# A change to a kernel

A Trainium2 kernel in raw Bass for eight cores. Each change is traced through the code before it is run; then its result is given, and at the end why.

## The inputs

From the reference program:

~~~python
kernel_name = 'mk_adj_preln_d4_adj_r2_31f38f'
~~~

The reference program's inputs, by name, type and shape, before any split over the cores:

~~~text
x: float32 [8, 1024, 64]
adj: float32 [1024, 1024]
L0_gnn_H: float32 [1024, 64]
L0_gnn_W: float32 [64, 64]
L0_gnn_W_ind: float32 [64, 64]
L0_gnn_a_node: float32 [64]
L0_gnn_a_gn: float32 [64]
L0_gnn_a_ge: float32 [64]
L0_gnn_fcW: float32 [64, 128]
L0_gnn_fcb: float32 [128]
L0_gnn_av: float32 [128]
L1_gnn_intervention_value: float32 [1, 64]
L1_gnn_W1: float32 [64, 128]
L1_gnn_b1: float32 [64]
L1_gnn_W2: float32 [64, 64]
L1_gnn_b2: float32 [64]
L2_gnn_Wh: float32 [8, 64, 128]
L2_gnn_bh: float32 [8, 128]
L2_gnn_W_out: float32 [1024, 64]
L2_gnn_b_out: float32 [64]
L3_gnn_W: float32 [64, 64]
~~~

## The kernel

This version passes the check below. Parts that the changes do not touch are left out, as marked.

~~~python
from contextlib import ExitStack
import numpy as np
import concourse.bass as bass
from concourse import mybir
B, N, F = 8, 1024, 64
E = 64
P = 128
T = N // P
TT = T // 2
HALF = N // 2
HEADS, HID = 8, 128
EPS = 1e-5
# ... lines 13 to 17 left out
ROWS = P // HEADS
GROUPS = N // ROWS
BLOCKS = GROUPS // 2
QUADS = 2
CAP = 64
COLS = QUADS * CAP
EACH = ROWS // TT
OCTS = BLOCKS // 8
# ... lines 26 to 36 left out
W1_COLS = dict(w1a=P, w1b=P, w2=P, w2t=P, w3t=P, b1=1, b2=1, b2_row=F, iv=F, b_out=F,
               wh_t=HEADS * P, wh=HEADS * HID, w_out=HEADS * F, bh=HEADS)
class Steps:
    def __init__(self, eng, sem):
        self.eng, self.sem, self.n = eng, sem, 0
    def did(self, ins):
        ins.then_inc(self.sem, 1)
        self.n += 1
    def wait(self):
        self.eng.wait_ge(self.sem, self.n)
# ... lines 47 to 55 left out
def half(par):
    return slice(par * F, (par + 1) * F)
def gnn_stack(nc, x, adj_t, adj_n, w0, w1, out):
    life = ExitStack()
    in_use = []
    def sb(name, shape, dt=fp32, scope=life):
        return scope.enter_context(nc.sbuf_tensor(name, shape, dt))
# ... lines 63 to 65 left out
    def sems(prefix, names):
        return {n: sem(f"{prefix}_{n}") for n in names.split()}
# ... lines 68 to 71 left out
    with life:
        ps = life.enter_context(nc.psum_tensor("ps", [P, 8, HALF], fp32))
        bank = [ps[:, i, :] for i in range(8)]
# ... lines 75 to 78 left out
        ident = sb("ident", [P, P])
        eps_col = sb("eps_col", [P, 1])
        one_col = sb("one_col", [P, 1])
        ones = sb("ones", [P, P])
# ... lines 83 to 87 left out
        adj16 = sb("adj16", [P, T, N], bf16)
        adjT = sb("adjT", [P, T, N])
        r2 = sb("r2", [P, T, F])
# ... lines 91 to 93 left out
        dinv = sb("dinv", [P, T])
        late = [adj16[:, i, :].bitcast(fp32) for i in range(T)]
        x3, hn3, z3, own3, res = (a.rearrange("p (t f) -> p t f", f=F) for a in late[:5])
        hT3, o3 = late[5:7]
        odd_n = sb("odd_n", [P, T])
# ... lines 99 to 104 stand in the diff
            return col[:, :].unsqueeze(2).to_broadcast([P, T, F])
        LN = "added stats var centred rooted inverse normal transposed ready"
        def ln_vector(eng, s, n=0, added=0, adds=(), between=None, to=xs, hn=hn, counted=0):
            for i, (tiles, rows, arrived) in enumerate(adds or [(slice(0, T), None, None)] * (n >= counted)):
                if arrived is not None:
                    eng.wait_ge(*arrived)
                if rows is not None:
                    nc.vector.tensor_tensor(to[:, tiles, :], xs[:, tiles, :], rows, ALU.add).then_inc(s["added"], 1)
                    eng.wait_ge(s["added"], added + i + 1)
                for t in range(tiles.start, tiles.stop):
                    nc.vector.bn_stats(ln_six[:, t, :], to[:, t, :]).then_inc(s["stats"], 1)
            if n >= counted:
                eng.wait_ge(s["stats"], (n + 1 - counted) * T)
# ... lines 118 to 134 left out
        def ln_scalar(eng, s, n=0):
# ... lines 136 to 149 left out
        def ln_tensor(eng, s, b, n=0, hn=hn):
# ... lines 151 to 155 left out
        def ln_transposed(eng, s, b, n=0, hT=hT):
            eng.wait_ge(s["transposed"], n + 1)
            nc.scalar.activation(hT[:, :], bank[b], ACT.Copy).then_inc(s["ready"], 1)
        def other_entries(eng, junk, q, done):
            if q >= 2:
                eng.wait_ge(done, q - 1)
            nc.vector.scalar_tensor_tensor(junk[:, q % 2, :], adjT[:, q, :], 0.0, adjT[:, q, :], ALU.not_equal,
                                           ALU.not_equal, accum_out=odd_n[:, q:q + 1]).then_inc(done, 1)
# ... lines 164 to 201 left out
        deg4, rdegT, indT, gT, mixT, cT, m1 = (sb(n, [P, HALF], scope=l0) for n in
# ... lines 203 to 208 left out
        CHUNK = 2
        x_in, w0a_in, w0_in, w1_in = (sem(n) for n in ("x_in", "w0a_in", "w0_in", "w1_in"))
        adj_in = [sem(f"adj_in{i}") for i in range(T // CHUNK)]
        k_ = sems("l0", "const zero zeroed ones own_v mask_t count mask_x ranks rank_out counted cnt_out slots_chosen weights "
                        "proj proj_s "
                        "s none_t none_n mask_n alpha_max top_p top_row top_n top_v alpha_exp alpha_t alpha_ts agg agg_out agg_exp g_f "
# ... lines 215 to 221 stand in the diff
        def slot_sums(part, par):
            b = bank[4] if par == 0 else bank[(3, 6)[part]]
# ... lines 224 to 227 left out
        def columns_of(tt):
            return slice(tt * P, (tt + 1) * P)
# ... lines 230 to 238 left out
        def more_tensor(eng):
            for i in range(E - SLOTS):
                eng.wait_ge(m_["chosen"], i + 1)
# ... lines 242 to 246 left out
                mm.then_inc(m_["gathered"], 1)
# ... lines 248 to 253 left out
        def more_vector(eng):
# ... lines 255 to 257 left out
            for i in range(E - SLOTS):
                k = SLOTS + i
                nc.vector.tensor_scalar(selx[:, :], rank[:, :], float(k + 1), None, ALU.is_equal)\
                    .then_inc(m_["chosen"], 1)
                eng.wait_ge(m_["gathered"], i + 1)
# ... lines 263 to 283 left out
                for par in range(2):
                    nc.vector.scalar_tensor_tensor(of_half(xz[:, :, :], par), of_half(xd[:, :, :], par), 1.0,
                                                   got_more(par)[:, :, 0:F], ALU.add, ALU.add).then_inc(m_["z"], 1)
# ... lines 287 to 294 left out
        with nc.Block() as block:
            @block.sync
            def _(eng):
# ... lines 298 to 300 left out
                for i in range(T // CHUNK):
                    s = slice(i * CHUNK, (i + 1) * CHUNK)
                    eng.dma_start(adjT[:, s, :], adj_t[:, s, :]).then_inc(adj_in[i], 16)
                eng.dma_start(w1_s[:, :], w1).then_inc(w1_in, 16)
# ... lines 305 to 307 left out
            def _(eng):
                nc.gpsimd.memset(ident[:, :], 0.0).then_inc(k_["zero"], 1)
                nc.gpsimd.memset(ones[:, :], 1.0).then_inc(k_["ones"], 1)
                nc.gpsimd.memset(eps_col[:, :], EPS).then_inc(k_["const"], 1)
                eng.wait_ge(k_["zero"], 1)
                eng.affine_select(out=ident[:, :], in_=ident[:, :], compare_op=ALU.not_equal, fill=1.0,
                                  base=0, pattern=[[-1, P]], channel_multiplier=1).then_inc(k_["const"], 1)
# ... lines 315 to 318 left out
                for mask in (tri, tri2, ones2):
                    nc.gpsimd.memset(mask[:, :], 1.0).then_inc(k_["zero"], 1)
                eng.wait_ge(k_["zero"], 4)
                for mask in (tri, tri2):
                    eng.affine_select(out=mask[:, :], in_=mask[:, :], compare_op=ALU.is_ge, fill=0.0,
                                      base=0, pattern=[[1, P]], channel_multiplier=-1).then_inc(k_["zeroed"], 1)
                eng.affine_select(out=ones2[:, 0:E], in_=ones2[:, 0:E], compare_op=ALU.is_ge, fill=0.0,
                                  base=E - 1, pattern=[[0, E]], channel_multiplier=-1).then_inc(k_["zeroed"], 1)
                eng.wait_ge(k_["zeroed"], 2)
                for mask in (tri2, ones2):
                    eng.affine_select(out=mask[:, E:P], in_=mask[:, E:P], compare_op=ALU.is_ge, fill=0.0,
                                      base=-E, pattern=[[0, E]], channel_multiplier=1).then_inc(k_["const"], 1)
# ... lines 331 to 340 left out
                nc.gpsimd.tensor_scalar(NN[:, :, :], NN[:, :, :], NEG_EDGE, None, ALU.add).then_inc(k_["none_n"], 1)
                eng.wait_ge(k_["beta"], 1)
                def blend(t):
                    eng.wait_ge(k_["diff"], t + 1)
                    nc.gpsimd.tensor_tensor(dd[:, t % RING, :, :], dd[:, t % RING, :, :],
                                            beta[:, t, :].unsqueeze(2).to_broadcast([P, SLOTS, F]), ALU.mult)\
                        .then_inc(k_["blended"], 1)
                def weigh(t):
                    eng.wait_ge(k_["wgt"], 1)
                    eng.wait_ge(k_["elu"], t + 1)
                    nc.gpsimd.tensor_tensor(ee[:, t, :, :], ee[:, t, :, :],
                                            wgt[:, t, :].unsqueeze(2).to_broadcast([P, SLOTS, F]), ALU.mult)\
# ... lines 353 to 361 stand in the diff
                    blend(t)
                    weigh(t - 2)
# ... lines 364 to 367 left out
            def _(eng):
                def unread(n):
                    for _ in range(n):
                        nc.tensor.matmul(bank[7][:, 0:P], ones[:, :], ones[:, :], start=True, stop=True)
                eng.wait_ge(k_["ones"], 1)
                unread(18)
                eng.wait_ge(k_["const"], FIRST_CONST)
                ln_tensor(eng, ln0, 4)
                unread(3)
# ... lines 377 to 379 left out
                eng.wait_ge(w0a_in, 16)
                for tt in range(TT):
# ... lines 382 to 387 stand in the diff
                eng.wait_ge(k_["mask_t"], 1)
                nc.tensor.matmul(bank[6], ones2[:, :], MT[:, :], start=True, stop=True).then_inc(k_["count"], 1)
# ... lines 390 to 394 left out
                for i, mask in enumerate((MT, MX)):
                    for tt in range(TT):
                        mm = nc.tensor.matmul(bank[4][:, i * T + 2 * tt:i * T + 2 * tt + 2], mask[:, columns_of(tt)],
                                              ones2[:, 0:P:E], start=True, stop=True)
                mm.then_inc(k_["counted"], 1)
                def degrees(i):
                    eng.wait_ge(adj_in[i], 16)
                    for a in range(CHUNK):
                        for par in range(2):
                            at = (2 * a + par) * 32
                            mm = nc.tensor.matmul(bank[5][at:at + 32, :], ones[:, 0:32],
                                                  adjT[:, CHUNK * i + a, par * HALF:(par + 1) * HALF],
                                                  start=i == 0, stop=i == T // CHUNK - 1)
                    if i == T // CHUNK - 1:
                        mm.then_inc(k_["deg"], 1)
                def neighbours(q):
                    if q % CHUNK == 0:
                        eng.wait_ge(adj_in[q // CHUNK], 16)
# ... lines 413 to 424 stand in the diff
                    tt, par = divmod(j, 2)
                    for d in range(2):
# ... lines 427 to 437 stand in the diff
                            for par in range(2):
                                mm = nc.tensor.matmul(slot_sums(part, par)[:, tt, k, :], sel[half(par), k, columns_of(tt)],
                                                      G[half(par), :, F + part], start=True, stop=True)
                    return mm
                def gathered(t):
                    tt, par = divmod(t, 2)
                    if t >= 2:
                        eng.wait_ge(k_["z"], t - 1)
                    for k in range(SLOTS):
                        dst = bank[2 * par + k // 5][:, k % 5 * F:(k % 5 + 1) * F]
                        for j in range(3):
                            mm = nc.tensor.matmul(dst, sel[half(par), k, columns_of(tt)], G[half(par), j, 0:F],
                                                  start=j == 0, stop=j == 2)
                    mm.then_inc(k_["gathered"], 1)
# ... lines 452 to 456 left out
                nc.tensor.transpose(bank[6][0:F, 0:P], he[:, :], ident[:, :]).then_inc(k_["heT_p"], 1)
# ... lines 458 to 463 left out
                gathered(1)
                need = more_flag(eng)
                eng.wait_ge(k_["tanh"], 1)
                nc.tensor.matmul(bank[6][:, 2 * P:2 * P + E], c["av"], th_e[:, 0:E], start=True, stop=True)
# ... lines 468 to 488 stand in the diff
                    mm = nc.tensor.matmul(bank[5][half(par), columns_of(tt)], rdeg[:, j:j + 1].to_broadcast([P, F]),
# ... lines 490 to 496 stand in the diff
                        eng.wait_ge(k_["gT"], tt - 1)
                    eng.wait_ge(k_["weighed"], 2 * tt + 2)
                    b = bank[(6, 5)[tt % 2]]
                    for k in range(SLOTS + 1):
                        for par in range(2):
                            t = 2 * tt + par
                            rows = ee[:, t, k, :] if k < SLOTS else extra[:, t, :]
                            mm = nc.tensor.matmul(b[half(par), 0:P], rows, ident[:, :], start=k == 0, stop=k == SLOTS)
# ... lines 505 to 509 left out
                eng.wait_ge(k_["ind_out"], 1)
                for par in range(2):
                    nc.tensor.matmul(bank[(4, 7)[par]], c["fc"][:, par * P:(par + 1) * P], indT[:, :],
                                     start=True, stop=True).then_inc(k_["ind_pre"], 1)
# ... lines 514 to 516 left out
                def before_mix(tt):
                    eng.wait_ge(k_["gT"], tt + 1)
                    if tt >= 1:
                        eng.wait_ge(k_["tanh_g"], tt)
                    for par in range(2):
                        mm = nc.tensor.matmul(bank[7][:, columns_of(par)], c["fc"][:, par * P:(par + 1) * P],
                                              gT[:, columns_of(tt)], start=True, stop=True)
                    mm.then_inc(k_["pre"], 1)
                def difference(tt):
                    eng.wait_ge(k_["tanh_g"], tt + 1)
                    if tt >= 1:
                        eng.wait_ge(k_["dif_tanh"], tt)
                    for par in range(2):
                        mm = nc.tensor.matmul(bank[4][half(par), columns_of(tt)], c["av"][:, 0:F], th_g[:, par, :],
                                              start=False, stop=True, skip_group_check=True)
# ... lines 532 to 538 stand in the diff
                for par in range(2):
                    nc.tensor.matmul(bank[4][half(par), :], nav[:, :], th_i[:, par, :], start=True, stop=False,
                                     skip_group_check=True)
                before_mix(1)
# ... lines 543 to 557 stand in the diff
                eng.wait_ge(k_["const"], FIRST_CONST)
                ln_scalar(eng, ln0)
                nc.scalar.preload_act_table(ACT.Exp)
# ... lines 561 to 573 left out
                eng.wait_ge(k_["top_v"], 1)
# ... lines 575 to 581 left out
                nc.scalar.activation(heT[:, :], bank[6][0:F, 0:P], ACT.Copy).then_inc(k_["heT_v"], 1)
# ... lines 583 to 587 left out
                def slot_exp(t):
                    eng.wait_ge(k_["z"], t + 1)
                    nc.scalar.activation(ee[:, t, :, :], zz[:, t % RING, :, :], ACT.Exp, bias=neg_one[:, :])\
# ... lines 591 to 602 stand in the diff
                if_more(eng, need, more_scalar)
                eng.wait_ge(k_["rdeg_p"], 1)
                nc.scalar.activation(rdegT[:, :], bank[5], ACT.Copy).then_inc(k_["rdeg_s"], 1)
                slot_exp(3)
                slot_exp(4)
                def group_out(tt):
                    eng.wait_ge(k_["summed"], tt + 1)
                    nc.scalar.activation(gT[:, columns_of(tt)], bank[(6, 5)[tt % 2]][:, 0:P], ACT.Identity,
                                         bias=neg_one[:, :]).then_inc(k_["gT"], 1)
                def group_tanh(tt):
                    eng.wait_ge(k_["pre"], tt + 1)
                    if tt >= 1:
                        eng.wait_ge(k_["dif"], tt)
                    nc.scalar.activation(th_g[:, :, :].rearrange("p a n -> p (a n)"), bank[7][:, 0:2 * P], ACT.Tanh,
                                         bias=c["fcb"]).then_inc(k_["tanh_g"], 1)
                def share(tt):
                    eng.wait_ge(k_["dif"], tt + 1)
                    nc.scalar.activation(cT[:, columns_of(tt)], bank[4][:, columns_of(tt)], ACT.Tanh, scale=0.5)\
                        .then_inc(k_["dif_tanh"], 1)
                group_out(0)
                for par in range(2):
                    eng.wait_ge(k_["ind_pre"], par + 1)
                    nc.scalar.activation(th_i[:, par, :], bank[(4, 7)[par]], ACT.Tanh, bias=c["fcb"])\
                        .then_inc(k_["ind_tanh"], 1)
# ... lines 627 to 642 left out
            def _(eng):
# ... lines 644 to 670 left out
                nc.vector.tensor_reduce(mrow[0:1, :, :], bank[5][0:1, 0:P].rearrange("p (a e) -> p e a", a=2).unsqueeze(1)
                                        .to_broadcast([1, 2, E, 2]), X, ALU.max).then_inc(k_["top_row"], 1)
# ... lines 673 to 676 left out
                nc.vector.tensor_copy(namax[:, :], bank[5][:, P:P + 1]).then_inc(k_["top_v"], 1)
                eng.wait_ge(k_["mask_x"], 1)
                eng.wait_ge(k_["ranks"], 1)
                nc.vector.tensor_tensor(rank[:, :], bank[7], MX[:, :], ALU.mult).then_inc(k_["rank_out"], 1)
                eng.wait_ge(k_["rank_out"], 1)
# ... lines 682 to 735 left out
                def diff(t):
                    eng.wait_ge(k_["gathered"], t + 1)
                    if t >= RING:
                        eng.wait_ge(k_["z"], t - RING + 1)
                    nc.vector.tensor_tensor(
                        by_bank(dd, t % RING), hW[:, t, 0:F].unsqueeze(1).unsqueeze(1).to_broadcast([P, 2, 5, F]),
                        slots_of(t), ALU.subtract).then_inc(k_["diff"], 1)
                def shifted(t):
                    eng.wait_ge(k_["blended"], t + 1)
                    if t >= RING:
                        eng.wait_ge(k_["elu"], t - RING + 1)
                    nc.vector.scalar_tensor_tensor(by_bank(zz, t % RING), by_bank(dd, t % RING), 1.0, slots_of(t),
                                                   ALU.add, ALU.add).then_inc(k_["z"], 1)
                def linear(t):
                    eng.wait_ge(k_["elu_exp"], t + 1)
# ... lines 751 to 759 stand in the diff
                eng.wait_ge(k_["none_n"], 1)
                eng.wait_ge(k_["se"], 1)
                nc.vector.tensor_tensor(sc[:, :, :], NN[:, :, :],
                                        bank[6][:, 2 * P:2 * P + E].unsqueeze(1).to_broadcast([P, T, E]),
                                        ALU.min).then_inc(k_["scored"], 1)
                st.did(nc.vector.tensor_copy(aggx[:, F + 1:F + 2], bank[6][:, 3 * P:3 * P + 1]))
                shifted(0)
# ... lines 767 to 792 left out
                def apart(tt):
                    cols = columns_of(tt)
                    eng.wait_ge(k_["gT"], tt + 1)
                    st.did(nc.vector.tensor_tensor(m1[:, cols], indT[:, cols], gT[:, cols], ALU.subtract))
                def group_mix(tt):
                    cols = columns_of(tt)
                    eng.wait_ge(k_["dif_tanh"], tt + 1)
                    st.wait()
                    st.did(nc.vector.scalar_tensor_tensor(m1[:, cols], cT[:, cols], -1.0, m1[:, cols], ALU.add, ALU.mult))
                    st.wait()
                    nc.vector.scalar_tensor_tensor(mixT[:, cols], m1[:, cols], -0.5, gT[:, cols], ALU.mult, ALU.add)\
                        .then_inc(k_["mixed"], 1)
# ... lines 805 to 811 stand in the diff
                def degree_inverse():
                    eng.wait_ge(k_["deg_t"], 1)
                    got = bank[5].rearrange("p (t j a r) -> p t j a r", t=TT, j=2, a=2)[:, :, :, :, 0]
                    to = deg[:, :].rearrange("p (t a) -> p t a", a=2)
                    st.did(nc.vector.tensor_copy(to, got[:, :, 0, :]))
                    st.wait()
                    st.did(nc.vector.tensor_tensor(to, to, got[:, :, 1, :], ALU.add))
                    st.wait()
                    st.did(nc.vector.tensor_scalar(rdeg[:, :], deg[:, :], 1.0, None, ALU.max))
                    st.wait()
# ... lines 822 to 831 stand in the diff
                eng.wait_ge(k_["ind"], 1)
                eng.wait_ge(k_["rdeg_s"], 1)
                nc.vector.tensor_tensor(indT[:, :], bank[7], rdegT[:, :], ALU.mult).then_inc(k_["ind_out"], 1)
                linear(3)
                shifted(5)
                diff(6)
                linear(4)
                diff(7)
                shifted(6)
                linear(5)
                shifted(7)
                eng.wait_ge(k_["ind_out"], 1)
# ... lines 844 to 857 left out
                eng.wait_ge(k_["stats"], T)
        l0.close()
        retire_semaphores()
        l2 = ExitStack()
        OT = sb("OT", [P, HEADS, HALF], scope=l2)
        adjM = sb("adjM", [P, T, N], bf16, scope=l2)
        Sel = sb("Sel", [P, T * 2 * OCTS, CAP, 8], bf16, scope=l2)
        rep = sb("rep", [P, T, HEADS, ROWS], bf16, scope=l2)
        pos = sb("pos", [P, T * GROUPS], bf16, scope=l2)
        gsum = sb("gsum", [P, 1], scope=l2)
# ... lines 868 to 874 stand in the diff
        gsq = OT[:, 0, :]
        anyf = OT[:, 1, :].rearrange("p (q g) -> p q g", q=T)
# ... lines 877 to 900 stand in the diff
                    for tt in (2 * a, 2 * a + 1):
                        mm = nc.tensor.matmul(rows_in[a][:, tt % 2 * P:(tt % 2 + 1) * P], src[:, tt * P:(tt + 1) * P],
                                              weight, start=True, stop=True)
                    mm.then_inc(v_["vnat"], 1)
                def neighbour_sum(qs, a):
                    for q in qs:
                        for par in range(2):
                            at = par * HALF + a * HALF // 2
                            mm = nc.tensor.matmul(hid_in[a][half(par), :], hn[:, q, :], adjT[:, q, at:at + HALF // 2],
                                                  start=False, stop=q == T - 1, skip_group_check=True)
                    return mm
                for step in range(MAX_STEPS):
# ... lines 913 to 915 left out
                    else:
                        eng.wait_ge(v_["w12_out"], 3)
                        src, w_own, w_sum = hidT, w12[:, 0:P], w12[:, P:2 * P]
                    for a in range(2):
                        if step > 0:
                            eng.wait_ge(v_["hid_out"], 2 * (step - 1) + a + 1)
                        in_rows(src, w_sum, a)
                        nc.tensor.matmul(hid_in[a], w_own, src[:, a * HALF // 2:(a + 1) * HALF // 2],
                                         start=True, stop=False, skip_group_check=True)
# ... lines 925 to 930 stand in the diff
                                             start=quad == 0, stop=False, skip_group_check=True)
                            for back in range(1, TT):
                                mm = nc.tensor.matmul(bank[3][:, (q0 + back) * GROUPS:q1 * GROUPS], ones16[:, :],
                                                      anyb[:, q0:q1 - back, :], start=False, stop=quad == QUADS - 1 and back == TT - 1,
                                                      skip_group_check=True)
                        mm.then_inc(v_["pos"], 1)
                    for part in range(2):
                        eng.wait_ge(v_["v"], 2 * step + part + 1)
                        for a in range(2):
                            mm = neighbour_sum(range(part * TT, (part + 1) * TT), a)
                            if part == 1:
                                mm.then_inc(v_["hid"], 1)
                for a in range(2):
                    eng.wait_ge(v_["hid_out"], 2 * (MAX_STEPS - 1) + a + 1)
                    in_rows(hidT, w["w2t"], a)
            @block.scalar
# ... lines 947 to 961 stand in the diff
                    for q in range(3 * step, min(3 * step + 3, T)):
                        for par in range(2):
                            rows = adjT[:, q, par * HALF:(par + 1) * HALF]
                            nc.scalar.activation(adjM[:, q, par * HALF:(par + 1) * HALF]
                                                 .rearrange("p (b t r) -> p b t r", t=TT, b=BLOCKS),
                                                 rows.rearrange("p (t b r) -> p b t r", t=TT, b=BLOCKS), ACT.Identity,
                                                 bias=far_col[:, :], scale=FAR).then_inc(v_["mask"], 1)
                    eng.wait_ge(v_["w12_out"], 3)
                    for a in range(2):
                        eng.wait_ge(v_["hid"], 2 * step + a + 1)
                        nc.scalar.activation(hidT[:, a * HALF // 2:(a + 1) * HALF // 2], hid_in[a], ACT.Relu,
                                             bias=(b12 if step else w["b1"])[:, :]).then_inc(v_["hid_out"], 1)
            @block.gpsimd
            def _(eng):
                nc.gpsimd.memset(far_col[:, :], -FAR).then_inc(v_["far"], 1)
                nc.gpsimd.memset(ones16[:, :], 1.0).then_inc(v_["far"], 1)
                nc.gpsimd.memset(Gbd[:, :, :], 0.0).then_inc(v_["zero"], 1)
# ... lines 979 to 995 stand in the diff
                                            ALU.max, apply_absolute_value=True).then_inc(v_["any_"], 1)
                def v_out(step):
                    for a in range(2):
                        eng.wait_ge(v_["vnat"], 2 * step + a + 1)
                        got = rows_in[a].rearrange("p (t f) -> p t f", f=F)
                        to = hn[:, a * TT:(a + 1) * TT, :]
                        if step == 0:
                            nc.vector.tensor_copy(to, got).then_inc(v_["v"], 1)
                        else:
                            eng.wait_ge(v_["w12_out"], 3)
                            nc.vector.tensor_tensor(to, got, b12_row[:, :].unsqueeze(1).to_broadcast([P, TT, F]),
                                                    ALU.add).then_inc(v_["v"], 1)
# ... lines 1008 to 1010 left out
                eng.wait_ge(v_["any_"], T)
                nc.vector.tensor_scalar(anyb[:, :, :], anyf[:, :, :], 0.0, None, ALU.is_gt).then_inc(v_["anyb"], 1)
                v_out(1)
                eng.wait_ge(v_["anyb"], 1)
                eng.wait_ge(v_["pos"], 1)
                nc.vector.tensor_tensor(pos[:, :], bank[3], anyb[:, :, :].rearrange("p q g -> p (q g)"), ALU.mult)\
                    .then_inc(v_["posm"], 1)
                eng.wait_ge(v_["posm"], 1)
                FIRST = 36
                def choose(ks):
                    for k in ks:
                        nc.vector.tensor_scalar(Sel[:, :, k, :], pos[:, :].rearrange("p (o b) -> p o b", b=8),
                                                float(k + 1), None, ALU.is_equal)\
                            .then_inc(v_["chosen"], 1)
# ... lines 1025 to 1027 left out
                nc.vector.tensor_tensor(xs[:, :, :], xs[:, :, :], w["b2_row"].unsqueeze(1).to_broadcast([P, T, F]),
                                        ALU.add).then_inc(v_["base"], 1)
                eng.wait_ge(v_["base"], 1)
        far = sb("far", [P, 2 * OCTS, QUADS, CAP, 2], bf16, scope=l2)
        p1, p2, p3 = (sb(n, [P, T, F], bf16, scope=l2) for n in ("p1", "p2", "p3"))
        xr = zT[:, :].rearrange("p (t f) -> p t f", f=F)
        Y = sb("Y", [P, BLOCKS, HEADS, TT, EACH], scope=l2)
# ... lines 1035 to 1042 left out
        q_ = sems("heads", "split1 rest split2 split3 y y_s y_v gathered xc_s xc_v far_p far_s far_v vt vt_s vt_v "
                           "scores top weights inverse normal turned turned_out values ot_s ot_v own odd_n")
        with ExitStack():
            @block.tensor
            def _(eng):
# ... lines 1048 to 1062 left out
                eng.wait_ge(v_["mask"], 2 * T)
                eng.wait_ge(v_["chosen"], CAP)
                for blk in range(OCTS):
                    distances(blk)
                eng.wait_ge(v_["dinv"], 1)
# ... lines 1068 to 1071 left out
                mm.then_inc(v_["dinv_p"], 1)
                ln_tensor(eng, ln, 6, 1)
                eng.wait_ge(ln["ready"], 2)
                eng.wait_ge(v_["g_out"], 2)
                for h in range(HEADS):
                    if h >= 4:
                        eng.wait_ge(q_["y_s"] if h % 2 == 0 else q_["y_v"], (h - 4) // 2 + 1)
                    if h == 1:
                        eng.wait_ge(v_["dinv_s"], 1)
# ... lines 1081 to 1086 left out
                def gathered(u):
                    o, quad = divmod(u, QUADS)
                    if u < 4:
                        eng.wait_ge(q_["far_s"] if u % 2 == 0 else q_["far_v"], u // 2 + 1)
                    elif u == 4:
                        eng.wait_ge(q_["y_s"], HEADS // 2)
                        eng.wait_ge(q_["y_v"], HEADS // 2)
                    for i in range(TT):
                        q = quad * TT + i
                        for j, part in enumerate((p1, p2, p3)):
                            for par in range(2):
                                g0 = (q * 2 + par) * OCTS + o
                                mm = nc.tensor.matmul(bank[u][half(par), :], part[:, q, :], Sel[:, g0, :, :],
                                                      start=i == 0 and j == 0, stop=i == TT - 1 and j == 2)
                    mm.then_inc(q_["gathered"], 1)
# ... lines 1102 to 1184 left out
            def _(eng):
# ... lines 1186 to 1246 left out
            def _(eng):
# ... lines 1248 to 1329 left out
        zf, z_nat, oT = taken(Y[:, :, :, :, :].rearrange("p b h t r -> p (b h t r)"), N, T * F, HALF)
        z_nat = z_nat.rearrange("p (t f) -> p t f", f=F)
# ... lines 1332 to 1335 left out
        h_ = sems("out", "own cat biased leaky joined z z_out zf z_nat z_natv scores masked own_top top weights turned "
                         "turned_s turned_v values oT back r2 worst bad flags inverse scaled adj")
# ... lines 1338 to 1356 left out
        def last_vector(eng, s, n, between=None):
# ... lines 1358 to 1366 left out
            nc.vector.tensor_tensor(own3[:, :, :], own3[:, :, :], x3[:, :, :], ALU.add).then_inc(s["base"], 1)
# ... lines 1368 to 1370 left out
            eng.wait_ge(v_["dinv_s"], 1)
            nc.vector.tensor_tensor(o3[:, :], bank[3], dinvT[:, :], ALU.mult).then_inc(s["scaled"], 1)
            eng.wait_ge(s["base"], 1)
            eng.wait_ge(s["back"], 1)
            nc.vector.tensor_tensor(late[4], late[3], bank[4], ALU.add).then_inc(s["sum"], 1)
# ... lines 1376 to 1383 left out
        with ExitStack():
            @block.sync
            def _(eng):
# ... lines 1387 to 1394 left out
            def _(eng):
# ... lines 1396 to 1417 left out
                transpose_back(bank[6], zT).then_inc(h_["z_nat"], 1)
# ... lines 1419 to 1436 left out
                def values(i, js):
                    eng.wait_ge(h_["turned_s"], 4 * i + 4)
                    eng.wait_ge(h_["turned_v"], 4 * i + 4)
                    eng.wait_ge(h_["z_natv"], 1)
# ... lines 1441 to 1458 left out
                nc.tensor.matmul(bank[0][0:1, 0:4], ones[:, 0:1], bad[:, :], start=True, stop=True)\
                    .then_inc(h_["bad"], 1)
# ... lines 1461 to 1466 stand in the diff
            def _(eng):
                for i in range(ITEMS):
# ... lines 1469 to 1475 left out
                nc.scalar.activation(zT[:, :], bank[7], ACT.Copy).then_inc(h_["z_out"], 1)
                for par in range(2):
                    nc.scalar.activation(zf[half(par), HALF:N], bank[7][half(1), :], ACT.Copy).then_inc(h_["zf"], 1)
                def weights(t):
# ... lines 1480 to 1482 left out
                    nc.scalar.activation(Po[:, t % 2, :], U[:, t % 2, :], ACT.Exp, bias=ntop[:, t:t + 1],
                                         accum_out=sum_o[:, t:t + 1]).then_inc(h_["weights"], 1)
                def turned(t):
                    eng.wait_ge(h_["turned"], t + 1)
                    nc.scalar.activation(PTo[:, t % 2, 0:4, t // 2, :], bank[4].rearrange("p (j n) -> p j n", j=4),
                                         ACT.Copy).then_inc(h_["turned_s"], 1)
# ... lines 1489 to 1496 left out
                nc.scalar.activation(oT, bank[7], ACT.Copy).then_inc(h_["oT"], 1)
# ... lines 1498 to 1500 left out
            def _(eng):
# ... lines 1502 to 1508 left out
                                                   ALU.mult, ALU.max).then_inc(h_["leaky"], 1)
                eng.wait_ge(h_["z_out"], 1)
# ... lines 1511 to 1517 stand in the diff
                        eng.wait_ge(h_["weights"], t - 1)
                    b = 2 * (t % 2)
                    nc.vector.memset(tick[:, :], 0.0).then_inc(h_["own_top"], 1)
                    eng.wait_ge(h_["own_top"], t + 1)
                    nc.vector.tensor_tensor_reduce(U[:, t % 2, :], ps[:, b:b + 2, :].rearrange("p a n -> p (a n)"),
                                                   adj16[:, t, :], 1.0, -3.0e38, ALU.mult, ALU.max,
# ... lines 1524 to 1531 left out
                eng.wait_ge(adj16_in, 16)
# ... lines 1533 to 1551 left out
                st.did(nc.vector.tensor_scalar(badrow[:, :], badrow[:, :], 1.0, None, ALU.min))
                st.wait()
                nc.vector.tensor_copy(flags[0:1, 1:2], badrow[:, :]).then_inc(h_["flags"], 1)
# ... lines 1555 to 1563 stand in the diff
                eng.wait_ge(h_["r2"], 1)
                def asked():
# ... lines 1566 to 1568 left out
        l2.close()
# ... lines 1570 to 1579 left out
        g_ = sems("any", "own adj hT y y_out scores shifted weights normal turned turned_out sum sum_out cat biased "
                         "leaky z z_out back zg back2 r2")
        d_ = sems("l4", L3)
        with ExitStack():
# ... lines 1584 to 1602 left out
            def attend_scalar(eng, i, dst):
                eng.wait_ge(g_["shifted"], i + 1)
# ... lines 1605 to 1611 left out
                nc.scalar.activation(dst, bank[4][0:F, 0:P], ACT.Copy).then_inc(g_["sum_out"], 1)
            def attend_vector(eng, st, i, t):
# ... lines 1614 to 1621 left out
                nc.vector.tensor_reduce(topg[:, :], Ug[:, :], X, ALU.max, negate=True).then_inc(g_["shifted"], 1)
# ... lines 1623 to 1627 left out
            def any_sync(eng):
                eng.wait_ge(h_["r2"], 1)
                eng.dma_start(adjF[:, :, :], adj_n).then_inc(g_["adj"], 16)
                eng.wait_ge(g_["adj"], 16)
                last_sync(eng, d_)
            def any_tensor(eng):
# ... lines 1634 to 1659 left out
                mm.then_inc(g_["back"], 1)
# ... lines 1661 to 1746 left out
        tt = min((k for k in range(TT) if used[g, k] < EACH), key=lambda k: (tile_load[a, k], k))
# ... lines 1748 to 1769 left out
def kernel(x, adj, L0_gnn_H, L0_gnn_W, L0_gnn_W_ind, L0_gnn_a_node, L0_gnn_a_gn, L0_gnn_a_ge, L0_gnn_fcW, L0_gnn_fcb,
# ... lines 1771 to 1782 left out
        np.repeat(np.asarray(L0_gnn_av).reshape(P, 1), P, axis=1), np.asarray(L0_gnn_fcb).reshape(P, 1)], 1)
    W1, W2, Wh, Wo = (np.asarray(a) for a in (L1_gnn_W1, L1_gnn_W2, L2_gnn_Wh, L2_gnn_W_out))
    wh_t = twice(np.transpose(Wh, (2, 0, 1)), axis=2).reshape(P, HEADS * P)
# ... lines 1786 to 1798 left out
~~~

## The check

Each version is built for the chip and then run in the instruction-level simulator with its race detector on. The run must end, and the outputs must be finite and agree with the reference within bounds. A version can fail by a data race, a semaphore race, a deadlock, NaN or inf, wrong values, a read of memory that it has not written, or a refusal by the build. The simulator fills memory that was never written with NaN and refuses most reads of bytes that still belong to an earlier tile.

## Change 1, to the kernel above

~~~diff
--- before.py
+++ after.py
@@ -99,6 +99,7 @@
         deg = sb("deg", [P, T])
         adj16_in = nc.alloc_semaphore(name="adj16_in")
         bad = sb("bad", [P, 4])
+        b2_rep = sb("b2_rep", [P, P])
         def flat(a):
             return a[:, :, :].rearrange("p t f -> p (t f)")
         def per_feature(col):
@@ -215,7 +216,7 @@
                         "he heT_p heT_v edge_z tanh se g_s small_g small_gv small_gexp beta sums_e small_s small_sv small_sexp "
                         "wgt scored cmax cmax_t flags "
                         "gathered diff blended z elu_exp elu weighed summed deg deg_out deg_t deg_n rdeg_p rdeg_s "
-                        "ind ind_out ind_pre ind_tanh gT pre tanh_g dif dif_tanh mixed back added stats")
+                        "b2 ind ind_out ind_pre ind_tanh gT pre tanh_g dif dif_tanh mixed back added stats")
         m_ = sems("more", "own chosen gathered small exp_small z exp_z done")
         ln0 = sems("ln0", LN)
         tile_order = [2 * tt + par for par in range(2) for tt in range(TT)]
@@ -353,9 +354,6 @@
                         .then_inc(k_["weighed"], 1)
                 for t in range(4):
                     blend(t)
-                for a in adj_in:
-                    eng.wait_ge(a, 16)
-                eng.dma_start(adj16[:, :, :], adj_n).then_inc(adj16_in, 16)
                 weigh(0)
                 weigh(1)
                 for t in range(4, T):
@@ -382,6 +380,7 @@
                     mm = nc.tensor.matmul(bank[tt][:, 0:258], hT[:, columns_of(tt)], c["proj"], start=True, stop=True)
                     if tt % 2 == 1:
                         mm.then_inc(k_["proj"], 1)
+                unread(4)
                 eng.wait_ge(k_["alpha_max"], 1)
                 nc.tensor.transpose(bank[5][0:1, 0:P], amax[:, :], ident[:, :]).then_inc(k_["top_p"], 1)
                 eng.wait_ge(k_["const"], CONSTS)
@@ -413,12 +412,13 @@
                     mm = adjacency_product(bank[7], hWi, q)
                     if q == T - 1:
                         mm.then_inc(k_["ind"], 1)
+                eng.wait_ge(k_["rank_out"], 1)
+                unread(2)
                 eng.wait_ge(k_["alpha_exp"], 1)
                 for tt in range(TT):
                     mm = nc.tensor.transpose(bank[6][:, columns_of(tt)], LG[:, columns_of(tt)], ident[:, :])
                 mm.then_inc(k_["alpha_t"], 1)
-                eng.wait_ge(k_["top_v"], 1)
-                degrees(0)
+                unread(2)
                 eng.wait_ge(k_["proj_s"], 6)
                 eng.wait_ge(k_["alpha_ts"], 1)
                 for j in range(T):
@@ -427,11 +427,11 @@
                         mm = nc.tensor.matmul(bank[0][half(d), 0:F + 1], alT[:, tt, half(par)], hW[:, j, :],
                                               start=j == 0, stop=j == T - 1)
                 mm.then_inc(k_["agg"], 1)
-                degrees(1)
-                eng.wait_ge(k_["rank_out"], 1)
-                neighbours(0)
                 eng.wait_ge(k_["cmax"], 1)
                 nc.tensor.transpose(bank[2][0:1, 0:P], cmax[:, :], ident[:, :]).then_inc(k_["cmax_t"], 1)
+                neighbours(0)
+                eng.wait_ge(k_["top_v"], 1)
+                degrees(0)
                 def slot_scores(part):
                     for tt in range(TT):
                         for k in range(SLOTS):
@@ -468,21 +468,23 @@
                 nc.tensor.matmul(bank[6][:, 3 * P:3 * P + 1], th_e[:, :], c["av"][:, 0:1], start=True, stop=True)\
                     .then_inc(k_["se"], 1)
                 neighbours(1)
-                degrees(2)
-                degrees(3)
+                degrees(1)
                 neighbours(2)
                 gathered(2)
                 eng.wait_ge(k_["scored"], 1)
                 eng.wait_ge(k_["g_s"], 2)
                 slot_scores(1).then_inc(k_["small_s"], 1)
+                degrees(2)
+                gathered(3)
+                degrees(3)
                 neighbours(3)
-                gathered(3)
-                neighbours(4)
+                gathered(4)
                 eng.wait_ge(k_["deg_out"], 1)
                 transpose_back(bank[5], deg4).then_inc(k_["deg_t"], 1)
-                gathered(4)
+                neighbours(4)
                 neighbours(5)
                 if_more(eng, need, more_tensor)
+                gathered(5)
                 eng.wait_ge(k_["deg_n"], 1)
                 for j in range(T):
                     tt, par = divmod(j, 2)
@@ -490,7 +492,6 @@
                                           ident[:, :], start=True, stop=True)
                 mm.then_inc(k_["rdeg_p"], 1)
                 neighbours(6)
-                gathered(5)
                 neighbours(7)
                 def summed(tt):
                     if tt >= 2:
@@ -532,7 +533,9 @@
                     mm.then_inc(k_["dif"], 1)
                 def back(tt):
                     eng.wait_ge(k_["mixed"], tt + 1)
-                    nc.tensor.transpose(bank[tt][:, 0:P], mixT[:, columns_of(tt)], ident[:, :])\
+                    if tt >= 2:
+                        eng.wait_ge(k_["added"], tt - 1)
+                    nc.tensor.transpose(bank[tt % 2][:, 0:P], mixT[:, columns_of(tt)], ident[:, :])\
                         .then_inc(k_["back"], 1)
                 eng.wait_ge(k_["ind_tanh"], 2)
                 before_mix(0)
@@ -543,15 +546,29 @@
                 difference(0)
                 summed(2)
                 difference(1)
-                back(0)
                 before_mix(2)
                 summed(3)
+                back(0)
                 difference(2)
                 back(1)
                 before_mix(3)
+                wt = w["wh_t"].rearrange("d (h a) -> d h a", h=HEADS)
+                def squared(hs):
+                    for h in hs:
+                        nc.tensor.matmul(bank[3][:, h * F:(h + 1) * F], wt[:, h, :], wt[:, h, 0:F],
+                                         start=True, stop=True)
+                eng.wait_ge(w1_in, 16)
+                eng.wait_ge(k_["z"], T)
+                squared(range(0, 4))
                 difference(3)
                 back(2)
+                eng.wait_ge(k_["b2"], 1)
+                nc.tensor.matmul(bank[6][:, 0:P], w["w2"], w["w1a"], start=True, stop=True)
+                nc.tensor.matmul(bank[6][:, P:2 * P], w["w2"], w["w1b"], start=True, stop=True)
+                nc.tensor.matmul(bank[6][:, 2 * P:2 * P + 1], w["w1a"], w["b2"], start=True, stop=True)
+                nc.tensor.matmul(bank[6][:, 3 * P:4 * P], b2_rep[:, :], w["w1b"], start=True, stop=True)
                 back(3)
+                squared(range(4, HEADS))
             @block.scalar
             def _(eng):
                 nc.scalar.preload_act_table(ACT.Sqrt)
@@ -591,12 +608,12 @@
                         .then_inc(k_["elu_exp"], 1)
                 slot_exp(0)
                 slot_exp(1)
-                eng.wait_ge(k_["deg"], 1)
-                nc.scalar.activation(deg4[:, :], bank[5], ACT.Copy).then_inc(k_["deg_out"], 1)
                 eng.wait_ge(k_["scored"], 2)
                 for t in range(T):
                     nc.scalar.activation(sc[:, t, :], sc[:, t, :], ACT.Exp, bias=nmx[:, t:t + 1],
                                          accum_out=zacc[:, t:t + 1]).then_inc(k_["sums_e"], 1)
+                eng.wait_ge(k_["deg"], 1)
+                nc.scalar.activation(deg4[:, :], bank[5], ACT.Copy).then_inc(k_["deg_out"], 1)
                 eng.wait_ge(k_["small_sv"], 3)
                 nc.scalar.activation(ex2[:, 1, :, :], ex2[:, 1, :, :], ACT.Exp).then_inc(k_["small_sexp"], 1)
                 slot_exp(2)
@@ -751,9 +768,9 @@
                     eng.wait_ge(k_["z"], t + 1)
                     nc.vector.scalar_tensor_tensor(ee[:, t, :, :], ee[:, t, :, :], 1.0,
                                                    zz[:, t % RING, :, :], ALU.min, ALU.max).then_inc(k_["elu"], 1)
-                diff(0)
                 eng.wait_ge(k_["small_gexp"], 1)
                 st.did(nc.vector.tensor_scalar(beta[:, :, :], ex2[:, 0, :, :], 1.0, None, ALU.add))
+                diff(0)
                 st.wait()
                 nc.vector.reciprocal(beta[:, :, :], beta[:, :, :]).then_inc(k_["beta"], 1)
                 diff(1)
@@ -805,7 +822,7 @@
                 def group_add(tt):
                     eng.wait_ge(k_["back"], tt + 1)
                     to = xs[:, 2 * tt:2 * tt + 2, :].rearrange("p a f -> p (a f)")
-                    nc.vector.tensor_tensor(to, to, bank[tt][:, 0:P], ALU.add).then_inc(k_["added"], 1)
+                    nc.vector.tensor_tensor(to, to, bank[tt % 2][:, 0:P], ALU.add).then_inc(k_["added"], 1)
                     eng.wait_ge(k_["added"], tt + 1)
                     for t in (2 * tt, 2 * tt + 1):
                         nc.vector.bn_stats(ln_six[:, t, :], xs[:, t, :]).then_inc(k_["stats"], 1)
@@ -822,10 +839,12 @@
                     nc.vector.reciprocal(rdeg[:, :], rdeg[:, :]).then_inc(k_["deg_n"], 1)
                 linear(1)
                 diff(4)
+                shifted(3)
                 degree_inverse()
-                shifted(3)
                 if_more(eng, need, more_vector)
                 nc.vector.memset(more[:, :], 0.0).then_inc(m_["done"], 1)
+                eng.wait_ge(w1_in, 16)
+                nc.vector.tensor_scalar(b2_rep[:, :], ones[:, :], w["b2"], None, ALU.mult).then_inc(k_["b2"], 1)
                 linear(2)
                 diff(5)
                 shifted(4)
@@ -868,7 +887,6 @@
         hidT = sb("hidT", [P, HALF], scope=l2)
         w12 = sb("w12", [P, 2 * P], scope=l2)
         b12, b12_row = sb("b12", [P, 1], scope=l2), sb("b12_row", [P, F], scope=l2)
-        b2_rep = sb("b2_rep", [P, P], scope=l2)
         anyb = sb("anyb", [P, T, GROUPS], bf16, scope=l2)
         far_col = sb("far_col", [P, 1], scope=l2)
         ones16 = sb("ones16", [P, P], bf16, scope=l2)
@@ -877,24 +895,15 @@
         odd = OT[:, 2:4, :].rearrange("p a n -> p (a n)").bitcast(bf16).rearrange("p (a n) -> p a n", a=2)
         ln = sems("ln", LN)
         hid_in, rows_in = ([bank[i][:, 0:HALF // 2] for i in pair] for pair in ((1, 0), (2, 4)))
-        v_ = sems("l1", "iv b2 hid hid_out vnat v w12 b12 w12_out any_ anyb pos posm "
-                        "mask far chosen rep zero g g_sq g_out base root dinv dinv_p dinv_s")
+        v_ = sems("l1", "iv hid hid_out vnat v b12 w12_out any_ anyb pos posm "
+                        "mask far chosen rep zero g_sq g_out base root dinv dinv_p dinv_s")
         program = ExitStack()
         block = program.enter_context(nc.Block())
         with ExitStack():
             @block.tensor
             def _(eng):
-                eng.wait_ge(v_["b2"], 1)
-                nc.tensor.matmul(bank[5][:, 0:P], w["w2"], w["w1a"], start=True, stop=True)
-                nc.tensor.matmul(bank[5][:, P:2 * P], w["w2"], w["w1b"], start=True, stop=True)
-                nc.tensor.matmul(bank[6][:, 0:1], w["w1a"], w["b2"], start=True, stop=True)
-                nc.tensor.matmul(bank[6][:, P:2 * P], b2_rep[:, :], w["w1b"], start=True, stop=True)\
-                    .then_inc(v_["w12"], 1)
-                wt = w["wh_t"].rearrange("d (h a) -> d h a", h=HEADS)
-                for h in range(HEADS):
-                    mm = nc.tensor.matmul(bank[7][:, h * F:(h + 1) * F], wt[:, h, :], wt[:, h, 0:F],
-                                          start=True, stop=True)
-                mm.then_inc(v_["g"], 1)
+                for _ in range(13):
+                    nc.tensor.matmul(bank[7][:, 0:P], ident[:, :], ones[:, :], start=True, stop=True)
                 eng.wait_ge(v_["iv"], 1)
                 transpose_pairs(bank[4], hn).then_inc(ln["transposed"], 1)
                 def in_rows(src, weight, a):
@@ -925,6 +934,7 @@
                     if step == 1:
                         eng.wait_ge(v_["anyb"], 1)
                         eng.wait_ge(v_["far"], 2)
+                        eng.wait_ge(v_["g_out"], 2)
                         for quad in range(QUADS):
                             q0, q1 = quad * TT, (quad + 1) * TT
                             nc.tensor.matmul(bank[3][:, q0 * GROUPS:q1 * GROUPS], tri[:, :], anyb[:, q0:q1, :],
@@ -947,15 +957,13 @@
             def _(eng):
                 ln_scalar(eng, ln)
                 nc.scalar.activation(dinv[:, :], deg[:, :], ACT.Sqrt, bias=one_col[:, :]).then_inc(v_["root"], 1)
-                eng.wait_ge(v_["w12"], 1)
-                nc.scalar.activation(w12[:, :], bank[5][:, 0:2 * P], ACT.Copy).then_inc(v_["w12_out"], 1)
+                nc.scalar.activation(w12[:, :], bank[6][:, 0:2 * P], ACT.Copy).then_inc(v_["w12_out"], 1)
                 ln_transposed(eng, ln, 4)
-                eng.wait_ge(v_["g"], 1)
-                nc.scalar.activation(gsq, bank[7], ACT.Square, accum_out=gsum[:, :]).then_inc(v_["g_sq"], 1)
+                nc.scalar.activation(gsq, bank[3], ACT.Square, accum_out=gsum[:, :]).then_inc(v_["g_sq"], 1)
                 eng.wait_ge(v_["zero"], 1)
                 for par in range(2):
                     nc.scalar.activation(Gbd[half(par), :, half(par)],
-                                         bank[7][half(par), :].rearrange("f (h a) -> f h a", h=HEADS), ACT.Copy)\
+                                         bank[3][half(par), :].rearrange("f (h a) -> f h a", h=HEADS), ACT.Copy)\
                         .then_inc(v_["g_out"], 1)
                 eng.wait_ge(v_["far"], 2)
                 for step in range(MAX_STEPS):
@@ -979,17 +987,17 @@
                 for g in range(T):
                     nc.gpsimd.tensor_copy(rep[:, g, :, :], ident[:, g * ROWS:(g + 1) * ROWS].unsqueeze(1)
                                           .to_broadcast([P, HEADS, ROWS])).then_inc(v_["rep"], 1)
+                eng.dma_start(adj16[:, :, :], adj_n).then_inc(adj16_in, 16)
             @block.vector
             def _(eng):
-                nc.vector.tensor_scalar(b2_rep[:, :], ones[:, :], w["b2"], None, ALU.mult).then_inc(v_["b2"], 1)
                 ln_vector(eng, ln, counted=1)
                 eng.wait_ge(v_["root"], 1)
                 nc.vector.reciprocal(dinv[:, :], dinv[:, :]).then_inc(v_["dinv"], 1)
                 eng.wait_ge(ln["normal"], 2)
                 nc.vector.tensor_copy(hn[0:1, 0, :], w["iv"][0:1, :]).then_inc(v_["iv"], 1)
-                eng.wait_ge(v_["w12"], 1)
-                nc.vector.tensor_tensor(b12[:, :], bank[6][:, 0:1], w["b1"], ALU.add).then_inc(v_["w12_out"], 1)
-                nc.vector.tensor_copy(b12_row[:, :], bank[6][:, P:P + F]).then_inc(v_["w12_out"], 1)
+                eng.wait_ge(v_["w12_out"], 1)
+                nc.vector.tensor_tensor(b12[:, :], bank[6][:, 2 * P:2 * P + 1], w["b1"], ALU.add).then_inc(v_["w12_out"], 1)
+                nc.vector.tensor_copy(b12_row[:, :], bank[6][:, 3 * P:3 * P + F]).then_inc(v_["w12_out"], 1)
                 def neighbours(q):
                     cols = adjT[:, q, :].rearrange("p (a t b r) -> p a b t r", a=2, t=TT, b=BLOCKS)
                     nc.vector.tensor_reduce(anyf[:, q, :].rearrange("p (a b) -> p a b", a=2), cols, XY,
@@ -1461,6 +1469,8 @@
                 eng.wait_ge(h_["oT"], 1)
                 transpose_back(bank[6], oT).then_inc(h_["back"], 1)
                 need["tensor"] = flag(eng)
+                for _ in range(24):
+                    nc.tensor.matmul(bank[7][:, 0:P], ident[:, :], ones[:, :], start=True, stop=True)
                 eng.wait_ge(h_["adj"], 16 * (T // CHUNK))
                 last_tensor(eng, c_, 2)
             @block.scalar
@@ -1511,7 +1521,9 @@
                 for par in range(2):
                     nc.vector.tensor_copy(zf[half(par), 0:HALF], zT[half(0), :]).then_inc(h_["zf"], 1)
                 eng.wait_ge(h_["z_nat"], 1)
-                nc.vector.tensor_copy(z_nat, bank[6].rearrange("p (t f) -> p t f", f=F)).then_inc(h_["z_natv"], 1)
+                nc.vector.tensor_tensor(z_nat, bank[6].rearrange("p (t f) -> p t f", f=F),
+                                        w["b_out"].unsqueeze(1).to_broadcast([P, T, F]), ALU.add)\
+                    .then_inc(h_["z_natv"], 1)
                 def masked(t):
                     eng.wait_ge(h_["scores"], t + 1)
                     if t >= 2:
@@ -1555,9 +1567,6 @@
                 eng.wait_ge(h_["back"], 1)
                 st.did(nc.vector.tensor_tensor(r2[:, :, :], bank[6].rearrange("p (t f) -> p t f", f=F),
                                                per_feature(sum_o), ALU.mult))
-                st.wait()
-                st.did(nc.vector.tensor_tensor(r2[:, :, :], r2[:, :, :],
-                                               w["b_out"].unsqueeze(1).to_broadcast([P, T, F]), ALU.add))
                 st.wait()
                 nc.vector.scalar_tensor_tensor(r2[:, :, :], r2[:, :, :], 0.01, r2[:, :, :], ALU.mult, ALU.max)\
                     .then_inc(h_["r2"], 1)
~~~

### Trace

1. Hunks in diff order.
 - `b2_rep` [P, P] fp32 moves from `l2` to `life`; `k_` gains "b2".
 - gpsimd in l0 loses the `adj_in` waits and the `adj16` DMA.
 - PE in l0: `unread(4)`, `unread(2)` twice (bank 7); the `rank_out` wait moves earlier, the `top_v` wait and `degrees(0)` later; `degrees`, `neighbours` and `gathered` are reordered.
 - `back(tt)` uses banks 0/1 with a wait on `added`; `squared` goes to bank 3 and the w2/w1 products to bank 6, all in l0.
 - Scalar: `deg_out` moves after `sums_e`.
 - Vector: `diff(0)` after the first beta step, `shifted(3)` before `degree_inverse`, `b2_rep` built in l0, `group_add` on `bank[tt % 2]`.
 - Second block: `b2`, `w12`, `g` dropped, 13 bank 7 matmuls, reads from banks 6 and 3, a `g_out` wait, the `adj16` DMA on gpsimd.
 - Last part: 24 bank 7 matmuls; `b_out` added into `z_nat` and no longer into `r2`.

2. `unread` and bank 7. `unread(4)` runs before the ranks are produced. The next pair follows `eng.wait_ge(k_["rank_out"], 1)`, and `rank_out` is the increment of the vector read of `bank[7]`. The last pair precedes `neighbours(0)`, which opens the sum in bank 7. No accumulation is cut and no reader is active.

3. Can the earlier `rank_out` wait block PE? Vector issues `rank_out` directly after `top_v`. The scalar wait on `top_v` precedes the alpha exp that PE needs for `alpha_t`, so nothing before `rank_out` can need `alpha_t`. In the old order no rank work stood between the two positions. There is no cycle.

4. Bank 5. `top_v` is the last read of the maxima and PE waits for it before `degrees(0)`. Calls 0, 1, 2, 3 accumulate with start only at i=0, in partition groups 0, 32, 64 and 96. Slot sums use banks 4, 3, 6 and `gathered` uses 0 to 3, so none cuts the sum.

5. Does the scalar `deg` wait close a cycle? `deg` comes from `degrees(3)`, which now follows `gathered(3)`, which waits z >= 2, i.e. `shifted(1)`. Could `shifted(1)` need `sums_e` or `small_sexp`? Scalar's `slot_exp(1)` waits z >= 2 and already stands before both, so `shifted(1)` cannot depend on them in the passing order. `slot_scores(1)` precedes `degrees(2)`, so `small_s` is not held back either.

6. `gathered(4)` waits z >= 3 and now comes before the `deg_out` wait. `shifted(2)` needs no scalar result issued after `deg_out`, and `deg_out` itself waits for `degrees(3)`, earlier on PE. Vector's `diff(4)` waits gathered >= 5, issued before the `deg_out` wait and `deg_t`. Then `shifted(3)` gives z = 4 before `degree_inverse`, which meets `gathered(5)` (z >= 4). `blended` = 4 comes from the first gpsimd loop, ahead of any `weigh`. `rdeg_p` after `gathered(5)` delays the `rdegT` copy, `slot_exp(3)` and what follows them on scalar. The bodies around `if_more` are partly left out; both versions run `gathered(4)` before it.

7. `diff(0)` after `small_gexp`: gpsimd's first blend waits for `beta` anyway and PE's `gathered(1)` has no z wait. `st.wait()` still covers the beta write.

8. `back`. `back(0)` and `back(1)` follow `summed(3)`, which waits `weighed` >= 8, so elu 8 and z 8: every slot read of banks 0 and 1 is over. `back(2)` waits `added` >= 1, the read of bank 0; `back(3)` waits `added` >= 2, the read of bank 1. Cycle? `group_mix(3)` needs `difference(3)`, which stands before `back(2)`, so even a vector order of all mixes and then the adds proceeds.

9. Bank 3. `squared(range(0, 4))` waits w1_in 16 and z 8, the last slot read. Each head writes 64 columns, 8 × 64 = 512 fp32, one bank, and no sum is open there. Operands are fp32 SBUF, legal for PE.

10. Bank 6. The products come after `difference(3)`, which needs `tanh_g` 4, hence `pre` 4, hence gT 4; so `group_out(2)` has read bank 6. Columns are 0:256, 256, and 384:512. `b2` waits for the vector write of `b2_rep`; its inputs are `w["b2"]` (w1_in) and `ones`, whose memset PE waited for before signals vector consumed. `b2_rep` adds 512 bytes while l0 is open; the total cannot be formed from the printed lines.

11. These products carry no increment, and scalar in the next block reads `bank[6]` and `bank[3]` with no semaphore of their own. What orders them? The l0 `with nc.Block()` closes, then `retire_semaphores()` runs, before the second block opens. `back(3)` covers the bank 6 products, since matmuls complete in order as the Trainium skill's TensorE page states, and vector consumes `back`. `squared(range(4, HEADS))` after it is covered by the block's end, whose internals are not printed, and for scalar's read of `bank[3]` also by the `ln["transposed"]` wait in `ln_transposed`, since those transposes follow it on PE. No printed line shows the boundary letting a matmul through.

12. Second block. Scalar copies bank 6 into `w12`, and vector waits `w12_out` >= 1 before reading bank 6, so two readers never meet in one bank, the collision the Trainium skill's PSUM page warns of. Vector then adds two, giving 3 as the waits expect. Column 2P and 3P:3P+F match the writes. Bank 3 is next written by the position sums, after `g_out` >= 2; both copies follow the square on scalar's FIFO. Scalar needs no step 1 result for them.

13. `adj16` DMA: the destination's printed readers are in the last part, behind `adj16_in` 16; the DMA only reads `adj_n`. The removed `adj_in` waits guarded no gpsimd read of `adjT` among the printed lines.

14. Last part. The 24 matmuls follow `oT` >= 1, scalar's read of bank 7. For `b_out`: r2 = (sum of w·(z+b)) / (sum of w) = old value + b, since `sum_o` is the accumulated sum of the same weights. `zT` and `zf` for the scores stay without bias. One PSUM input and one SBUF input are legal.

15. Forecast: the reordered waits have no cycle, and every reused bank has its last reader covered. The riskiest new access is scalar's read of `bank[3]` after the unsignalled last `squared`, closed by the end of the l0 `nc.Block()`, the retirement behind it and the `ln["transposed"]` wait. The version is expected to pass.

Verdict before the run: it passes the check (chance of passing: 80 in 100).

### Result

The version passed the check. It also gave the right result on a Trainium2 chip.

## Why change 1 passed

A near version failed with a data race:

~~~text
PsumBankConflict: PSUM bank conflict (core 0): DVE READ(ps) and the earlier Activation READ(ps) both use PSUM bank 6, partitions 0-31, and nothing orders them: the earlier instruction is Activation instruction #51 and engine DVE is only synchronized with Activation instructions through #50.
Prior Instruction I-4797 : ACT Activation out=[dt.float32@w12_set:[[256, 128], [1, 256]]] in=[dt.float32@ps_set+3072:[[4096, 128], [1, 256]], 0, 1, 0] func=ActivationFunctionType.Copy  update:S[l1_w12_out]++1
[cut]
~~~

From that version to this one:

~~~diff
--- before.py
+++ after.py
@@ -996,4 +996,5 @@
                 eng.wait_ge(ln["normal"], 2)
                 nc.vector.tensor_copy(hn[0:1, 0, :], w["iv"][0:1, :]).then_inc(v_["iv"], 1)
+                eng.wait_ge(v_["w12_out"], 1)
                 nc.vector.tensor_tensor(b12[:, :], bank[6][:, 2 * P:2 * P + 1], w["b1"], ALU.add).then_inc(v_["w12_out"], 1)
                 nc.vector.tensor_copy(b12_row[:, :], bank[6][:, 3 * P:3 * P + F]).then_inc(v_["w12_out"], 1)
~~~

The easiest place to break is PSUM bank 6 at the start of the second block. Change 1 puts the w2/w1 products and the two bias products all in bank 6: columns 0:256, column 256 and columns 384:512. Scalar copies the first part into `w12` and vector reads the other two for `b12` and `b12_row`. The columns are disjoint, but both engines read the same bank and partitions. The Trainium skill's PSUM page counts two reads on one bank × quadrant by different engines as a collision.

The line that keeps them apart is `eng.wait_ge(v_["w12_out"], 1)` on vector. Before vector's own two increments, the only increment of `w12_out` is the one attached to scalar's copy, so the count of 1 means the copy is complete.

The near version lacks exactly that line. Its message names the pair: the Activation copy of 256 columns at `ps_set+3072`, I-4797, Activation instruction #51, against a DVE read of bank 6, with DVE synchronized only through #50. #50 is likely the `Sqrt` that writes `dinv`, which stands directly before the copy on scalar and which vector reaches through its `root` wait. `w12` was filled from bank 5 before the change, so scalar's copy and vector's reads were then in different banks.

The products themselves are issued before the first block ends and carry no signal; the passing run reported nothing on them.

The trace in hindsight. The forecast was right. Step 12 decided it: it read the `w12_out` >= 1 wait as keeping scalar's and vector's reads of bank 6 apart, which the near run confirms. Step 11 left open how the end of the first block and `retire_semaphores()` order the unsignalled matmuls; those lines are not printed, and the passing check and chip run settle that no fault showed there. Steps 5 and 6 leaned on left-out scalar and vector lines for the absence of a cycle, and step 10 left the space total open; the clean build settles the second, and the clean run the first on the paths that ran.

To carry over. When a change moves results read by two engines into one PSUM bank and quadrant, check that a completion wait or a barrier separates the two engines' accesses even if both only read and their columns are disjoint.
